# A change to a kernel

A Trainium2 kernel in raw Bass. Each change is traced through the code before it is run; then its result is given, and at the end why.

## The inputs

The reference program's inputs, by name, type and shape:

~~~text
r_bottom_output: float32 [512, 128]
ids: int32 [512, 26]
tbl_0: float32 [125000, 128]
tbl_1: float32 [12500, 128]
tbl_2: float32 [1250, 128]
tbl_3: float32 [1000, 128]
tbl_4: float32 [1000, 128]
tbl_5: float32 [1000, 128]
tbl_6: float32 [12500, 128]
tbl_7: float32 [1000, 128]
tbl_8: float32 [1000, 128]
tbl_9: float32 [1250, 128]
tbl_10: float32 [1000, 128]
tbl_11: float32 [12500, 128]
tbl_12: float32 [1250, 128]
tbl_13: float32 [1250, 128]
tbl_14: float32 [12500, 128]
tbl_15: float32 [12500, 128]
tbl_16: float32 [1250, 128]
tbl_17: float32 [1250, 128]
tbl_18: float32 [12500, 128]
tbl_19: float32 [12500, 128]
tbl_20: float32 [1000, 128]
tbl_21: float32 [1250, 128]
tbl_22: float32 [12500, 128]
tbl_23: float32 [1250, 128]
tbl_24: float32 [1000, 128]
tbl_25: float32 [1000, 128]
W_top1: float32 [479, 512]
b_top1: float32 [512]
W_top2: float32 [512, 256]
b_top2: float32 [256]
W_top3: float32 [256, 1]
~~~

## The kernel

This version passes the check below.

~~~python
import concourse.bass as bass
from concourse import mybir
from contextlib import ExitStack
B = 512
D = 128
TABLES = 26
FEATURES = TABLES + 1
TILES = B // 128
LAST = TILES - 1
GROUPS = 32
BANK_GROUPS = GROUPS // 2
ROWS = COLS = FEATURES - 1
KTILES = 4
FIRST = FEATURES - 4 * KTILES
MOVES = [
    (range(7, 11), 0, 10, 0, 14),
    (range(3, 7), 0, 6, 0, 24),
    (range(1, 3), 0, 2, 0, 30)]
BIAS_QUADRANT, BIAS_ROW = 3, 31
N1, N2 = 512, 256
K2 = N1 // 128
LOOKED_UP = [3, 4, 5, 7, 8, 10, 20, 24, 25]
LOOKED = len(LOOKED_UP)
VOCAB = 1000
VP = 125
VP_MAIN = VP // 16 * 16
VK = VOCAB // VP
FIRST_CHUNKS = 2
RING = 3
HOT_RING = 14
CHUNKS = KTILES + 1 + 2
CHUNK_RING = 2 * RING
SLOT_TABLE = [None] + LOOKED_UP + [f for f in range(TABLES) if f not in LOOKED_UP]
def parts_through(t):
    return t + 1 + sum(halved <= t for halved in (LAST - 1, LAST))
def dve_tiles(i):
    return VK - 1 - i % 2
def act_tiles_before(i):
    return i * VK - sum(dve_tiles(j) for j in range(i))
BANKS = [range(g, min(g + 4, FEATURES)) for g in range(LOOKED + 1, FEATURES, 4)]
def tower(nc, bottom, ids, hot_ids, tables, w1, w2, b2, w3, out):
    fp32, fp32r, i32 = mybir.dt.float32, mybir.dt.float32r, mybir.dt.int32
    ALU, ACT = mybir.AluOpType, mybir.ActivationFunctionType
    ctx = ExitStack()
    with ctx:
        def sb(name, shape, dt=fp32):
            return ctx.enter_context(nc.sbuf_tensor(name, shape, dt))
        def pb(name, shape):
            return ctx.enter_context(nc.psum_tensor(name, shape, fp32))
        def sem(name):
            return ctx.enter_context(nc.semaphore(name))
        idx = sb("idx", [128, TILES * TABLES], i32)
        hot = sb("hot", [128, RING, B], i32)
        row0 = sb("row0", [VP, 1], i32)
        row0f = sb("row0f", [VP, 1])
        minus_k = sb("minus_k", [VP, 2])
        tab = sb("tab", [128, RING, VK, D])
        tab_hi = sb("tab_hi", [VP, 2, VK, D], fp32r)
        tab_lo = sb("tab_lo", [VP, 2, VK, D], fp32r)
        square = sb("square", [VP, B])
        onehot = sb("onehot", [VP, HOT_RING, B], fp32r)
        bot = sb("bot", [128, TILES, D])
        emb = sb("emb", [128, 2, TABLES - LOOKED, D])
        embT = sb("embT", [128, TILES, 128, FEATURES])
        bot_hi = sb("bot_hi", [128, TILES, 128], fp32r)
        bot_lo = sb("bot_lo", [128, TILES, 128], fp32r)
        prod = sb("prod", [128, KTILES, 128])
        stage = sb("stage", [FIRST - 1, FIRST - 1, 128])
        prod_hi = sb("prod_hi", [128, KTILES, 128], fp32r)
        prod_lo = sb("prod_lo", [128, KTILES, 128], fp32r)
        w_hi = sb("w_hi", [128, CHUNKS, N1], fp32r)
        w_lo = sb("w_lo", [128, CHUNKS, N1], fp32r)
        b2s = sb("b2s", [1, N2])
        w3s = sb("w3s", [128, N2])
        b2_hi = sb("b2_hi", [1, N2], fp32r)
        b2_lo = sb("b2_lo", [1, N2], fp32r)
        ones = sb("ones", [128, 128])
        ones_r = sb("ones_r", [1, 128], fp32r)
        ident = sb("ident", [128, 128])
        h1 = sb("h1", [128, N1])
        h1T_hi = sb("h1T_hi", [128, K2, 128], fp32r)
        h1T_lo = sb("h1T_lo", [128, K2, 128], fp32r)
        h2w = sb("h2w", [128, N2])
        y = sb("y", [128, TILES])
        pT = [pb(f"pT{i}", [128, 512]) for i in range(2)]
        pG = [pb(f"pG{i}", [128, 2, 512]) for i in range(2)]
        pH1 = pb("pH1", [128, N1])
        pH2 = pb("pH2", [128, N2])
        s_ids = sem("s_ids")
        s_hotids = [sem(f"s_hotids{i}") for i in range(LOOKED)]
        s_tab = [sem(f"s_tab{i}") for i in range(LOOKED)]
        s_tab0_rest = sem("s_tab0_rest")
        s_bot = sem("s_bot")
        s_w = [sem(f"s_w{c}") for c in range(CHUNKS)]
        s_small = sem("s_small")
        s_b2 = sem("s_b2")
        s_ident0 = sem("s_ident0")
        s_ident = sem("s_ident")
        s_row0 = sem("s_row0")
        s_row0f = sem("s_row0f")
        s_rel = sem("s_rel")
        s_ones = sem("s_ones")
        s_prod1 = sem("s_prod1")
        s_row = [[sem(f"s_row{t}_{k}") for k in range(len(BANKS))] for t in range(TILES)]
        s_tabhi = sem("s_tabhi")
        s_tablo = sem("s_tablo")
        s_hotv = sem("s_hotv")
        s_sq = sem("s_sq")
        s_hota = sem("s_hota")
        s_look = sem("s_look")
        s_lookc = sem("s_lookc")
        s_bank = sem("s_bank")
        s_bankv = sem("s_bankv")
        s_banka = sem("s_banka")
        s_bothi = sem("s_bothi")
        s_botlo = sem("s_botlo")
        s_whi = sem("s_whi")
        s_wlo = sem("s_wlo")
        s_gram = sem("s_gram")
        s_gv = sem("s_gv")
        s_ga = sem("s_ga")
        s_stv = sem("s_stv")
        s_sta = sem("s_sta")
        s_moved = sem("s_moved")
        s_movedp = sem("s_movedp")
        s_phi = sem("s_phi")
        s_plo = sem("s_plo")
        s_l1 = sem("s_l1")
        s_h1 = sem("s_h1")
        s_h1p = sem("s_h1p")
        s_h1hi = sem("s_h1hi")
        s_h1lo = sem("s_h1lo")
        s_l2 = sem("s_l2")
        s_y = sem("s_y")
        s_out = sem("s_out")
        block = ctx.enter_context(nc.Block())
        w1_hi, w1_lo = w_hi[:, 0:KTILES + 1, :], w_lo[:, 0:KTILES + 1, :]
        w2_hi, w2_lo = (w[:, KTILES + 1:, :].rearrange("p c (k n) -> p (c k) n", n=N2) for w in (w_hi, w_lo))
        def bank_slots(t, i):
            slots = BANKS[i]
            return embT[:, t, :, slots[0]:slots[-1] + 1]
        def bank(t, i):
            return pT[(t * len(BANKS) + i) % 2][:, 0:128 * len(BANKS[i])].rearrange(
                "d (f p) -> d f p", p=128)
        def hot_rows(i, k):
            return onehot[:, (i * VK + k) % HOT_RING, :]
        def wait_hot_free(engine, i, k):
            if i * VK + k >= HOT_RING:
                engine.wait_ge(s_look, i * VK + k - HOT_RING + 1)
        def chunk(c):
            table = (LOOKED + (c % CHUNK_RING) // 2) % RING
            return tab[:, table, VK // 2 * (c % 2):VK // 2 * (c % 2 + 1), :].rearrange("p k d -> p (k d)")
        def even(t, i):
            return (t * len(BANKS) + i) % 2 == 0
        def gram_blocks(t):
            return pG[t % 2][:, :, 0:BANK_GROUPS * COLS].rearrange("p b (i c) -> p b i c", c=COLS)
        def h1_turned(t, half):
            return pG[t % 2][:, half, 0:256].rearrange("p (k b) -> p k b", b=128)
        def first_columns(copy, t, halves, quadrants):
            for s in quadrants:
                last = copy(stage[:, :, 64 * halves[0] + s:64 * (halves[-1] + 1):4].rearrange(
                                "p k (b i) -> p b i k", i=BANK_GROUPS),
                            gram_blocks(t)[32 * s:32 * s + FIRST - 1, halves[0]:halves[-1] + 1, :, 0:FIRST - 1])
            return last
        def last_columns(copy, t, halves, quadrants):
            for s in quadrants:
                for j in range(4):
                    first = FIRST + 4 * j
                    rows = first + 3
                    last = copy(prod[32 * j:32 * j + rows, :, 64 * halves[0] + s:64 * (halves[-1] + 1):4].rearrange(
                                    "p k (b i) -> p b i k", i=BANK_GROUPS),
                                gram_blocks(t)[32 * s:32 * s + rows, halves[0]:halves[-1] + 1, :, first - 1:first + 3])
            return last
        def h1_parts(t):
            if t < LAST:
                return [(pH1[:, :], slice(0, N1))]
            return [(pH1[:, 0:N1 // 2], slice(0, N1 // 2)), (pT[1][:, 0:N1 // 2], slice(N1 // 2, N1))]
        def move(engine, moved, columns, f0, f1, j, row):
            engine.dma_start(prod[32 * j + row:32 * j + row + f1 - f0, 0:len(columns), :],
                             stage[f0:f1, columns[0] - 1:columns[-1], :]).then_inc(moved, 16)
        @block.sync
        def _(sp):
            def load_table(i, p0, p1, k0, k1, loaded):
                sp.dma_start(tab[p0:p1, i % RING, k0:k1, :], tables[LOOKED_UP[i]].rearrange(
                    "(p k) d -> p k d", k=VK)[p0:p1, k0:k1, :]).then_inc(loaded, 16)
            def load_lookup(i):
                if i >= RING:
                    sp.wait_ge(s_look, (i - RING + 1) * VK)
                sp.dma_start(hot[:, i % RING, :], hot_ids[i:i + 1, :].broadcast_to([128, B])).then_inc(s_hotids[i], 16)
                load_table(i, 0, VP_MAIN, 0, VK, s_tab[i])
                load_table(i, VP_MAIN, VP, 0, VK, s_tab[i])
            def load_weights(c):
                if c < CHUNK_RING:
                    sp.wait_ge(s_look, (LOOKED - RING + c // 2 + 1) * VK)
                else:
                    sp.wait_ge(s_wlo, c - CHUNK_RING + 1)
                if c <= KTILES:
                    dst, src = chunk(c), w1[:, c, :]
                else:
                    dst = chunk(c).rearrange("p (k n) -> p k n", n=N2)
                    src = w2.rearrange("(k p) n -> p k n", p=128)[:, 2 * (c - KTILES - 1):2 * (c - KTILES), :]
                sp.dma_start(dst, src).then_inc(s_w[c], 16)
            sp.dma_start(idx[:, :], ids.rearrange("(p t) f -> p (t f)", t=TILES)).then_inc(s_ids, 16)
            load_table(0, 0, VP_MAIN, 0, VK // 2, s_tab[0])
            load_table(0, VP_MAIN, VP, 0, VK, s_tab[0])
            load_table(0, 0, VP_MAIN, VK // 2, VK, s_tab0_rest)
            sp.dma_start(bot[:, :, :], bottom.rearrange("(p t) d -> p t d", t=TILES)).then_inc(s_bot, 16)
            load_lookup(1)
            load_lookup(2)
            sp.dma_start(b2s[:, :], b2.unsqueeze(0)).then_inc(s_small, 16)
            sp.dma_start(w3s[:, :], w3.rearrange("n o -> o n").broadcast_to([128, N2])).then_inc(s_small, 16)
            for i in range(RING, LOOKED):
                load_lookup(i)
            for c in range(CHUNKS):
                load_weights(c)
            for t in range(TILES):
                sp.wait_ge(s_stv, parts_through(t))
                sp.wait_ge(s_sta, parts_through(t))
                if t > 0:
                    sp.wait_ge(s_phi, t)
                    sp.wait_ge(s_plo, t)
                for step in MOVES if t < LAST else MOVES[1:]:
                    move(sp, s_moved, *step)
            sp.wait_ge(s_y, TILES)
            sp.dma_start(out.rearrange("(p t) o -> p (t o)", t=TILES), y[:, :]).then_inc(s_out, 16)
            sp.wait_ge(s_out, 16)
        @block.gpsimd
        def _(pool):
            nc.gpsimd.iota(row0[:, :], [[0, 1]], base=0, channel_multiplier=VK).then_inc(s_row0, 1)
            nc.gpsimd.memset(ident[:, :], 0.0).then_inc(s_ident0, 1)
            pool.wait_ge(s_ident0, 1)
            nc.gpsimd.affine_select(out=ident[:, :], in_=ident[:, :], compare_op=ALU.not_equal, fill=1.0,
                                    base=0, pattern=[[-1, 128]], channel_multiplier=1).then_inc(s_ident, 1)
            pool.wait_ge(s_ids, 16)
            for t in range(TILES):
                for i, slots in enumerate(BANKS):
                    if t >= 2:
                        pool.wait_ge(s_bank, 1 + (t - 2) * len(BANKS) + i + 1)
                    for g in slots:
                        f = SLOT_TABLE[g]
                        c = t * TABLES + f
                        nc.gpsimd.indirect_dma_start(
                            out=emb[:, t % 2, g - LOOKED - 1, :], out_offset=None, in_=tables[f],
                            in_offset=bass.IndirectOffsetOnAxis(ap=idx[:, c:c + 1], axis=0),
                        ).then_inc(s_row[t][i], 16)
            pool.wait_ge(s_stv, parts_through(LAST))
            pool.wait_ge(s_sta, parts_through(LAST))
            pool.wait_ge(s_phi, LAST)
            pool.wait_ge(s_plo, LAST)
            move(nc.gpsimd, s_movedp, *MOVES[0])
        @block.vector
        def _(dve):
            def copy_bank(t, i):
                if even(t, i):
                    dve.wait_ge(s_bank, 1 + t * len(BANKS) + i + 1)
                    nc.vector.tensor_copy(bank_slots(t, i), bank(t, i).rearrange("d f p -> d p f")).then_inc(s_bankv, 1)
            def subtract(lo, whole, hi):
                return nc.vector.tensor_tensor(lo, whole, hi, ALU.subtract)
            def low_products(t):
                if t > 0:
                    dve.wait_ge(s_l1, t)
                dve.wait_ge(s_gv, parts_through(t))
                dve.wait_ge(s_phi, t + 1)
                subtract(prod_lo[:, :, :], prod[:, :, :], prod_hi[:, :, :]).then_inc(s_plo, 1)
            def copy_stage(t, halves=(0, 1)):
                dve.wait_ge(s_gram, 2 * t + halves[-1] + 1)
                if t > 0:
                    dve.wait_ge(s_moved, 16 * len(MOVES) * t)
                first_columns(nc.vector.tensor_copy, t, halves, (0, 1)).then_inc(s_stv, 1)
            def copy_products(t, halves=(0, 1)):
                if t == 0:
                    dve.wait_ge(s_prod1, 1)
                else:
                    dve.wait_ge(s_phi, t)
                    dve.wait_ge(s_plo, t)
                last_columns(nc.vector.tensor_copy, t, halves, (0, 1)).then_inc(s_gv, 1)
            def low_weights(c0, c1):
                for c in range(c0, c1):
                    dve.wait_ge(s_whi, c + 1)
                    subtract(w_lo[:, c, :], chunk(c), w_hi[:, c, :]).then_inc(s_wlo, 1)
            def low_h1(t):
                for half in range(2):
                    dve.wait_ge(s_h1hi, 2 * t + half + 1)
                    if t > 0:
                        dve.wait_ge(s_l2, t)
                    subtract(h1T_lo[:, 2 * half:2 * half + 2, :], h1_turned(t, half),
                             h1T_hi[:, 2 * half:2 * half + 2, :]).then_inc(s_h1lo, 1)
            def layer3(t):
                dve.wait_ge(s_l2, t + 1)
                if t > 0:
                    dve.wait_ge(s_y, t)
                nc.vector.scalar_tensor_tensor(out=h2w[:, :], in0=pH2[:, :], scalar=0.0, in1=w3s[:, :],
                                               op0=ALU.max, op1=ALU.mult, accum_out=y[:, t:t + 1]).then_inc(s_y, 1)
            for m in range(2):
                nc.vector.memset(minus_k[:, m:m + 1], -float(VK - 2 + m))
            nc.vector.memset(ones[:, :], 1.0).then_inc(s_ones, 1)
            dve.wait_ge(s_row0, 1)
            nc.vector.tensor_copy(row0f[:, :], row0[:, :]).then_inc(s_row0f, 1)
            dve.wait_ge(s_row0f, 1)
            for i in range(LOOKED):
                dve.wait_ge(s_hotids[i], 16)
                nc.vector.tensor_scalar(hot[0:VP, i % RING, :], hot[0:VP, i % RING, :], row0f[:, :], None,
                                        ALU.subtract).then_inc(s_rel, 1)
                dve.wait_ge(s_rel, i + 1)
                for k in range(dve_tiles(i)):
                    wait_hot_free(dve, i, k)
                    nc.vector.tensor_scalar(hot_rows(i, k), hot[0:VP, i % RING, :], float(k), None,
                                            ALU.is_equal).then_inc(s_hotv, 1)
                dve.wait_ge(s_tabhi, i + 2)
                if i >= 2:
                    dve.wait_ge(s_look, (i - 1) * VK)
                subtract(tab_lo[:, i % 2, :, :], tab[0:VP, i % RING, :, :], tab_hi[:, i % 2, :, :]).then_inc(s_tablo, 1)
                if 2 <= i < 2 + len(BANKS):
                    copy_bank(0, i - 2)
            low_weights(0, FIRST_CHUNKS)
            for i in range(LOOKED - 2, len(BANKS)):
                copy_bank(0, i)
            dve.wait_ge(s_bothi, 1)
            subtract(bot_lo[:, :, :], embT[:, :, :, 0], bot_hi[:, :, :]).then_inc(s_botlo, 1)
            dve.wait_ge(s_small, 32)
            nc.vector.tensor_copy(ones_r[:, :], ones[0:1, :]).then_inc(s_b2, 1)
            nc.vector.tensor_copy(b2_hi[:, :], b2s[:, :]).then_inc(s_b2, 1)
            dve.wait_ge(s_b2, 2)
            subtract(b2_lo[:, :], b2s[:, :], b2_hi[:, :]).then_inc(s_b2, 1)
            copy_bank(1, 0)
            copy_bank(1, 1)
            low_weights(2, 3)
            copy_bank(1, 2)
            copy_bank(1, 3)
            low_weights(3, 4)
            copy_bank(1, 4)
            low_weights(4, KTILES + 1)
            copy_stage(0)
            copy_bank(2, 0)
            copy_bank(2, 1)
            copy_products(0)
            low_products(0)
            copy_stage(1)
            low_weights(KTILES + 1, CHUNKS)
            copy_products(1)
            copy_bank(2, 2)
            low_h1(0)
            copy_bank(2, 3)
            copy_bank(2, 4)
            low_products(1)
            layer3(0)
            copy_stage(2, [0])
            copy_products(2, [0])
            copy_stage(2, [1])
            copy_products(2, [1])
            copy_bank(3, 0)
            copy_bank(3, 1)
            low_h1(1)
            low_products(2)
            copy_bank(3, 2)
            layer3(1)
            copy_bank(3, 3)
            copy_bank(3, 4)
            copy_stage(3, [0])
            copy_products(3, [0])
            low_h1(2)
            copy_stage(3, [1])
            copy_products(3, [1])
            layer3(2)
            low_products(3)
            low_h1(3)
            layer3(3)
        @block.scalar
        def _(act):
            def copy_bank(t, i):
                if not even(t, i):
                    act.wait_ge(s_bank, 1 + t * len(BANKS) + i + 1)
                    nc.scalar.copy(bank_slots(t, i), bank(t, i).rearrange("d f p -> d p f")).then_inc(s_banka, 1)
            def start_lookup(i):
                if i >= 2:
                    act.wait_ge(s_look, (i - 1) * VK)
                step = VK // 2 if i == 0 else VK
                for k in range(0, VK, step):
                    if k == 0:
                        act.wait_ge(s_tab[i], 32)
                    else:
                        act.wait_ge(s_tab0_rest, 16)
                    nc.scalar.copy(tab_hi[:, i % 2, k:k + step, :], tab[0:VP, i % RING, k:k + step, :]).then_inc(s_tabhi, 1)
                act.wait_ge(s_rel, i + 1)
                for k in range(dve_tiles(i), VK):
                    n = act_tiles_before(i) + k - dve_tiles(i)
                    if n > 0:
                        act.wait_ge(s_hota, n)
                    nc.scalar.activation(square[:, :], hot[0:VP, i % RING, :], ACT.Square,
                                         bias=minus_k[:, k - VK + 2:k - VK + 3]).then_inc(s_sq, 1)
                    act.wait_ge(s_sq, n + 1)
                    wait_hot_free(act, i, k)
                    nc.scalar.activation(hot_rows(i, k), square[:, :], ACT.Relu,
                                         bias=ones[0:VP, 0:1], scale=-1.0).then_inc(s_hota, 1)
            def high_weights(c0, c1):
                for c in range(c0, c1):
                    act.wait_ge(s_w[c], 16)
                    nc.scalar.copy(w_hi[:, c, :], chunk(c)).then_inc(s_whi, 1)
            def high_products(t):
                if t > 0:
                    act.wait_ge(s_l1, t)
                act.wait_ge(s_gv, parts_through(t))
                act.wait_ge(s_ga, parts_through(t))
                act.wait_ge(s_moved, 16 * (len(MOVES) * (t + 1) - (t == LAST)))
                if t == LAST:
                    act.wait_ge(s_movedp, 16)
                nc.scalar.copy(prod_hi[:, :, :], prod[:, :, :]).then_inc(s_phi, 1)
            def copy_stage(t, halves=(0, 1)):
                act.wait_ge(s_gram, 2 * t + halves[-1] + 1)
                if t > 0:
                    act.wait_ge(s_moved, 16 * len(MOVES) * t)
                first_columns(nc.scalar.copy, t, halves, (2, 3)).then_inc(s_sta, 1)
            def copy_products(t, halves=(0, 1)):
                if t == 0:
                    act.wait_ge(s_prod1, 1)
                else:
                    act.wait_ge(s_phi, t)
                    act.wait_ge(s_plo, t)
                last_columns(nc.scalar.copy, t, halves, (2, 3)).then_inc(s_ga, 1)
            def relu(t, halves=(0, 1)):
                for half in halves:
                    act.wait_ge(s_l1, t + 1 if t < LAST else t + 1 + half)
                    if t > 0:
                        act.wait_ge(s_h1p, 2 * (t - 1) + half + 1)
                    cols = slice(N1 // 2 * half, N1 // 2 * (half + 1))
                    psum = pH1[:, cols] if t < LAST else h1_parts(t)[half][0]
                    nc.scalar.activation(h1[:, cols], psum, ACT.Relu).then_inc(s_h1, 1)
            def high_h1(t, halves=(0, 1)):
                for half in halves:
                    act.wait_ge(s_h1p, 2 * t + half + 1)
                    if t > 0:
                        act.wait_ge(s_l2, t)
                    nc.scalar.copy(h1T_hi[:, 2 * half:2 * half + 2, :], h1_turned(t, half)).then_inc(s_h1hi, 1)
            act.wait_ge(s_ones, 1)
            nc.scalar.copy(prod[:, :, :], ones[:, :].unsqueeze(1).broadcast_to([128, KTILES, 128])).then_inc(s_prod1, 1)
            act.wait_ge(s_prod1, 1)
            act.dma_start(hot[:, 0, :], hot_ids[0:1, :].broadcast_to([128, B])).then_inc(s_hotids[0], 16)
            start_lookup(0)
            for i in range(LOOKED):
                if i + 1 < LOOKED:
                    start_lookup(i + 1)
                else:
                    high_weights(0, FIRST_CHUNKS)
                if i == 0:
                    act.wait_ge(s_bank, 1)
                    nc.scalar.copy(embT[:, :, :, 0], pT[1][:, :].rearrange("d (t p) -> d t p", p=128)).then_inc(s_banka, 1)
                act.wait_ge(s_look, (i + 1) * VK)
                nc.scalar.copy(embT[:, :, :, 1 + i], pG[i % 2][:, 0, :].rearrange(
                    "d (t p) -> d t p", p=128)).then_inc(s_lookc, 1)
                if 0 < i <= len(BANKS):
                    copy_bank(0, i - 1)
            act.wait_ge(s_banka, 1)
            nc.scalar.copy(bot_hi[:, :, :], embT[:, :, :, 0]).then_inc(s_bothi, 1)
            copy_bank(1, 0)
            copy_bank(1, 1)
            high_weights(2, 3)
            copy_bank(1, 2)
            copy_bank(1, 3)
            high_weights(3, 4)
            copy_bank(1, 4)
            high_weights(4, KTILES + 1)
            copy_stage(0)
            copy_bank(2, 0)
            copy_bank(2, 1)
            copy_products(0)
            high_products(0)
            copy_stage(1)
            high_weights(KTILES + 1, CHUNKS)
            copy_products(1)
            relu(0)
            copy_bank(2, 2)
            high_h1(0)
            copy_bank(2, 3)
            high_products(1)
            copy_bank(2, 4)
            copy_stage(2, [0])
            copy_products(2, [0])
            copy_stage(2, [1])
            copy_products(2, [1])
            relu(1)
            copy_bank(3, 0)
            copy_bank(3, 1)
            high_h1(1)
            high_products(2)
            copy_bank(3, 2)
            copy_bank(3, 3)
            copy_bank(3, 4)
            relu(2)
            copy_stage(3, [0])
            copy_products(3, [0])
            high_h1(2)
            copy_stage(3, [1])
            copy_products(3, [1])
            high_products(3)
            for half in range(2):
                relu(3, [half])
                high_h1(3, [half])
        @block.tensor
        def _(pe):
            def transpose_bank(t, i):
                slots = BANKS[i]
                pe.wait_ge(s_row[t][i], 16 * len(slots))
                n = (t * len(BANKS) + i) // 2
                if not even(t, i):
                    pe.wait_ge(s_banka, 1 + n)
                elif n > 0:
                    pe.wait_ge(s_bankv, n)
                for m, g in enumerate(slots):
                    last = nc.tensor.transpose(bank(t, i)[:, m, :], emb[:, t % 2, g - LOOKED - 1, :], ident[:, :])
                last.then_inc(s_bank, 1)
            def gram(t, half):
                if half == 0:
                    copied = (t + 1) * len(BANKS)
                    pe.wait_ge(s_bankv, (copied + 1) // 2)
                    pe.wait_ge(s_banka, 1 + copied // 2)
                for i in range(BANK_GROUPS):
                    for s in range(4):
                        p = 4 * (half * BANK_GROUPS + i) + s
                        last = nc.tensor.matmul(gram_blocks(t)[32 * s:32 * s + ROWS, half, i, :],
                                                embT[:, t, p, 0:ROWS], embT[:, t, p, 1:FEATURES], start=True, stop=True)
                last.then_inc(s_gram, 1)
            def high_terms(psum, a_hi, b_hi, b_lo, start, ready):
                for k in range(b_hi.shape[1]):
                    ready(k)
                    nc.tensor.matmul(psum, a_hi[:, k, :], b_hi[:, k, :], start=start and k == 0, stop=False)
                    nc.tensor.matmul(psum, a_hi[:, k, :], b_lo[:, k, :], start=False, stop=False)
            def low_terms(psum, a_lo, b_hi, stop, ready):
                K = b_hi.shape[1]
                for k in range(K):
                    ready(k)
                    last = nc.tensor.matmul(psum, a_lo[:, k, :], b_hi[:, k, :], start=False, stop=stop and k == K - 1)
                return last
            def layer1_bottom(t):
                if t == 0:
                    pe.wait_ge(s_wlo, KTILES + 1)
                    pe.wait_ge(s_bothi, 1)
                    pe.wait_ge(s_botlo, 1)
                else:
                    pe.wait_ge(s_h1, 2 * t)
                for psum, cols in h1_parts(t):
                    high_terms(psum, bot_hi[:, t:t + 1, :], w1_hi[:, KTILES:, cols], w1_lo[:, KTILES:, cols], True,
                               lambda k: None)
                    low_terms(psum, bot_lo[:, t:t + 1, :], w1_hi[:, KTILES:, cols], False, lambda k: None)
            def layer1_high(t, part, ks=range(KTILES)):
                psum, cols = part
                k0, k1 = ks[0], ks[-1] + 1
                high_terms(psum, prod_hi[:, k0:k1, :], w1_hi[:, k0:k1, cols], w1_lo[:, k0:k1, cols], False,
                           lambda k: pe.wait_ge(s_phi, t + 1))
            def layer1_low(t, part):
                psum, cols = part
                low_terms(psum, prod_lo, w1_hi[:, 0:KTILES, cols], True,
                          lambda k: pe.wait_ge(s_plo, t + 1)).then_inc(s_l1, 1)
            def layer1_products(t):
                for part in h1_parts(t):
                    layer1_high(t, part)
                    layer1_low(t, part)
            def transpose_h1(t, halves=(0, 1)):
                for half in halves:
                    pe.wait_ge(s_h1, 2 * t + half + 1)
                    for n in range(2):
                        col = 128 * (2 * half + n)
                        last = nc.tensor.transpose(h1_turned(t, half)[:, n, :], h1[:, col:col + 128], ident[:, :])
                    last.then_inc(s_h1p, 1)
            def layer2_high(t, half):
                if half == 0:
                    if t == 0:
                        pe.wait_ge(s_wlo, CHUNKS)
                        pe.wait_ge(s_b2, 3)
                    else:
                        pe.wait_ge(s_y, t)
                    nc.tensor.matmul(pH2[:, :], ones_r[:, :], b2_hi[:, :], start=True, stop=False)
                    nc.tensor.matmul(pH2[:, :], ones_r[:, :], b2_lo[:, :], start=False, stop=False)
                tiles = slice(2 * half, 2 * half + 2)
                high_terms(pH2[:, :], h1T_hi[:, tiles, :], w2_hi[:, tiles, :], w2_lo[:, tiles, :], False,
                           lambda k: pe.wait_ge(s_h1hi, 2 * t + half + 1))
            def layer2_low(t, half):
                tiles = slice(2 * half, 2 * half + 2)
                last = low_terms(pH2[:, :], h1T_lo[:, tiles, :], w2_hi[:, tiles, :], half == 1,
                                 lambda k: pe.wait_ge(s_h1lo, 2 * t + half + 1))
                if half == 1:
                    last.then_inc(s_l2, 1)
            def layer2(t):
                for half in range(2):
                    layer2_high(t, half)
                for half in range(2):
                    layer2_low(t, half)
            for i in range(LOOKED):
                if i >= 2:
                    pe.wait_ge(s_lookc, i - 1)
                for k in range(VK):
                    pe.wait_ge(s_tabhi, i + 1 if i == 0 and k < VK // 2 else i + 2)
                    if k < dve_tiles(i):
                        pe.wait_ge(s_hotv, i * VK - act_tiles_before(i) + k + 1)
                    else:
                        pe.wait_ge(s_hota, act_tiles_before(i) + k - dve_tiles(i) + 1)
                    nc.tensor.matmul(pG[i % 2][:, 0, :], tab_hi[:, i % 2, k, :], hot_rows(i, k),
                                     start=(k == 0), stop=False)
                pe.wait_ge(s_tablo, i + 1)
                for k in range(VK):
                    nc.tensor.matmul(pG[i % 2][:, 0, :], tab_lo[:, i % 2, k, :], hot_rows(i, k),
                                     start=False, stop=(k == VK - 1)).then_inc(s_look, 1)
                if i == 0:
                    pe.wait_ge(s_ident, 1)
                    pe.wait_ge(s_bot, 16)
                    for t in range(TILES):
                        last = nc.tensor.transpose(pT[1][:, 128 * t:128 * (t + 1)], bot[:, t, :], ident[:, :])
                    last.then_inc(s_bank, 1)
                elif i <= len(BANKS):
                    transpose_bank(0, i - 1)
            transpose_bank(1, 0)
            transpose_bank(1, 1)
            pe.wait_ge(s_lookc, LOOKED)
            gram(0, 0)
            transpose_bank(1, 2)
            transpose_bank(1, 3)
            transpose_bank(1, 4)
            gram(0, 1)
            transpose_bank(2, 0)
            transpose_bank(2, 1)
            gram(1, 0)
            layer1_bottom(0)
            gram(1, 1)
            layer1_products(0)
            transpose_bank(2, 2)
            transpose_h1(0)
            transpose_bank(2, 3)
            layer2(0)
            transpose_bank(2, 4)
            gram(2, 0)
            layer1_bottom(1)
            gram(2, 1)
            layer1_products(1)
            transpose_bank(3, 0)
            transpose_bank(3, 1)
            transpose_h1(1)
            layer2(1)
            transpose_bank(3, 2)
            layer1_bottom(2)
            whole, = h1_parts(2)
            layer1_high(2, whole, range(0, 2))
            transpose_bank(3, 3)
            layer1_high(2, whole, range(2, 3))
            transpose_bank(3, 4)
            layer1_high(2, whole, range(3, 4))
            layer1_low(2, whole)
            gram(3, 0)
            transpose_h1(2)
            gram(3, 1)
            layer2(2)
            layer1_bottom(3)
            first, second = h1_parts(3)
            layer1_high(3, first)
            layer1_low(3, first)
            layer1_high(3, second)
            transpose_h1(3, [0])
            layer1_low(3, second)
            layer2_high(3, 0)
            transpose_h1(3, [1])
            layer2_low(3, 0)
            layer2_high(3, 1)
            layer2_low(3, 1)
def weight_rows():
    import numpy as np
    zero = FEATURES * (FEATURES - 1) // 2 + D + 1
    feature = [0] + [f + 1 for f in SLOT_TABLE[1:]]
    rows = np.full((4, 32, KTILES + 1), zero)
    place = {(f, g): ((g - FIRST) // 4, f, (g - FIRST) % 4) for g in range(FIRST, FEATURES) for f in range(g)}
    for columns, f0, f1, j, row in MOVES:
        place.update({(f, g): (j, row + f - f0, k) for k, g in enumerate(columns) for f in range(f0, min(f1, g))})
    for (f, g), at in place.items():
        a, b = sorted((feature[f], feature[g]))
        rows[at] = a * (2 * FEATURES - a - 1) // 2 + b - a - 1
    rows[BIAS_QUADRANT, BIAS_ROW, 0] = zero - 1
    rows = rows.reshape(128, KTILES + 1)
    rows[:, KTILES] = zero - 1 - D + np.arange(D)
    return rows
def kernel(**inputs):
    import numpy as np
    import concourse.bacc as bacc
    from concourse import mybir
    from concourse.bass_utils import run_bass_kernel_spmd as run
    nc = bacc.Bacc("TRN2", target_bir_lowering=False, num_devices=1)
    w1 = np.asarray(inputs["W_top1"])
    b1 = np.asarray(inputs["b_top1"])
    ids = np.asarray(inputs["ids"])
    arrays = {"bottom": inputs["r_bottom_output"], "ids": ids}
    arrays["hot_ids"] = ids.reshape(128, TILES, TABLES).transpose(2, 1, 0)[LOOKED_UP].reshape(LOOKED, B)
    arrays.update({f"tbl_{f}": inputs[f"tbl_{f}"] for f in range(TABLES)})
    arrays["w1"] = np.concatenate([w1, b1[None], np.zeros_like(b1[None])])[weight_rows()]
    arrays.update({"w2": inputs["W_top2"], "b2": inputs["b_top2"], "w3": inputs["W_top3"]})
    arrays = {name: np.ascontiguousarray(a) for name, a in arrays.items()}
    aps = {name: nc.dram_tensor(name, a.shape, mybir.dt.from_np(a.dtype), kind="ExternalInput").ap()
           for name, a in arrays.items()}
    out = nc.dram_tensor("out", (B, 1), mybir.dt.float32, kind="ExternalOutput").ap()
    tower(nc, aps["bottom"], aps["ids"], aps["hot_ids"], [aps[f"tbl_{f}"] for f in range(TABLES)],
          aps["w1"], aps["w2"], aps["b2"], aps["w3"], out)
    r = run(nc, [arrays], core_ids=[0])
    return r.results[0]["out"]
~~~

## The check

Each version is built for the chip and then run in the instruction-level simulator with its race detector on. The run must end, and the outputs must be finite and agree with the reference within bounds. A version can fail by a data race, a semaphore race, a deadlock, NaN or inf, wrong values, a read of memory that it has not written, or a refusal by the build. The simulator fills memory that was never written with NaN and refuses most reads of bytes that still belong to an earlier tile. The race detector takes semaphore waits and drains, with what follows from them, as order. Queue order serves between TensorE's matmuls and transposes, except in the row-tile case below; on another engine it does not order a compute instruction's write after an earlier compute instruction's read, whatever the distance. It also counts as data races, when nothing orders them, two engines on one PSUM bank and 32-partition quadrant, reads included; two matmuls from different row tiles of one tiling mode into one bank and quadrant; and two Pool instructions in which different Q7 cores both read or both write the same 16 partitions, the cores being counted from each operand's start partition. A wait on an engine's compute instruction covers its earlier compute instructions. Most reads of SBUF or PSUM bytes last written under another tensor's name are refused, padding included.

## Change 1, to the kernel above

~~~diff
--- before.py
+++ after.py
@@ -31,8 +31,8 @@
 CHUNKS = KTILES + 1 + 2
 CHUNK_RING = 2 * RING
 SLOT_TABLE = [None] + LOOKED_UP + [f for f in range(TABLES) if f not in LOOKED_UP]
-def parts_through(t):
-    return t + 1 + sum(halved <= t for halved in (LAST - 1, LAST))
+LAST_PARTS = 2
+SHIFTS = 16 + 4 * len(MOVES)
 def dve_tiles(i):
     return VK - 1 - i % 2
 def act_tiles_before(i):
@@ -64,8 +64,9 @@
         embT = sb("embT", [128, TILES, 128, FEATURES])
         bot_hi = sb("bot_hi", [128, TILES, 128], fp32r)
         bot_lo = sb("bot_lo", [128, TILES, 128], fp32r)
-        prod = sb("prod", [128, KTILES, 128])
-        stage = sb("stage", [FIRST - 1, FIRST - 1, 128])
+        prod = sb("prod", [128, 4, KTILES, GROUPS])
+        pairs = sb("pairs", [128, COLS, GROUPS])
+        stage = sb("stage", [FIRST - 1, 4, FIRST - 1, GROUPS])
         prod_hi = sb("prod_hi", [128, KTILES, 128], fp32r)
         prod_lo = sb("prod_lo", [128, KTILES, 128], fp32r)
         w_hi = sb("w_hi", [128, CHUNKS, N1], fp32r)
@@ -119,6 +120,8 @@
         s_gram = sem("s_gram")
         s_gv = sem("s_gv")
         s_ga = sem("s_ga")
+        s_pairv = sem("s_pairv")
+        s_paira = sem("s_paira")
         s_stv = sem("s_stv")
         s_sta = sem("s_sta")
         s_moved = sem("s_moved")
@@ -156,28 +159,30 @@
             return pG[t % 2][:, :, 0:BANK_GROUPS * COLS].rearrange("p b (i c) -> p b i c", c=COLS)
         def h1_turned(t, half):
             return pG[t % 2][:, half, 0:256].rearrange("p (k b) -> p k b", b=128)
-        def first_columns(copy, t, halves, quadrants):
+        def gram_half(t, half):
+            return (pairs[:, :, BANK_GROUPS * half:BANK_GROUPS * (half + 1)],
+                    gram_blocks(t)[:, half, :, :].rearrange("p i c -> p c i"))
+        def first_columns(copy, half, quadrants):
             for s in quadrants:
-                last = copy(stage[:, :, 64 * halves[0] + s:64 * (halves[-1] + 1):4].rearrange(
-                                "p k (b i) -> p b i k", i=BANK_GROUPS),
-                            gram_blocks(t)[32 * s:32 * s + FIRST - 1, halves[0]:halves[-1] + 1, :, 0:FIRST - 1])
+                last = copy(stage[:, s, :, BANK_GROUPS * half:BANK_GROUPS * (half + 1)].rearrange("p k i -> p i k"),
+                            gram_blocks(LAST)[32 * s:32 * s + FIRST - 1, half, :, 0:FIRST - 1])
             return last
-        def last_columns(copy, t, halves, quadrants):
+        def last_columns(copy, half, quadrants):
             for s in quadrants:
                 for j in range(4):
                     first = FIRST + 4 * j
                     rows = first + 3
-                    last = copy(prod[32 * j:32 * j + rows, :, 64 * halves[0] + s:64 * (halves[-1] + 1):4].rearrange(
-                                    "p k (b i) -> p b i k", i=BANK_GROUPS),
-                                gram_blocks(t)[32 * s:32 * s + rows, halves[0]:halves[-1] + 1, :, first - 1:first + 3])
+                    last = copy(prod[32 * j:32 * j + rows, s, :, BANK_GROUPS * half:BANK_GROUPS * (half + 1)].rearrange(
+                                    "p k i -> p i k"),
+                                gram_blocks(LAST)[32 * s:32 * s + rows, half, :, first - 1:first + 3])
             return last
         def h1_parts(t):
             if t < LAST:
                 return [(pH1[:, :], slice(0, N1))]
             return [(pH1[:, 0:N1 // 2], slice(0, N1 // 2)), (pT[1][:, 0:N1 // 2], slice(N1 // 2, N1))]
         def move(engine, moved, columns, f0, f1, j, row):
-            engine.dma_start(prod[32 * j + row:32 * j + row + f1 - f0, 0:len(columns), :],
-                             stage[f0:f1, columns[0] - 1:columns[-1], :]).then_inc(moved, 16)
+            engine.dma_start(prod[32 * j + row:32 * j + row + f1 - f0, :, 0:len(columns), :],
+                             stage[f0:f1, :, columns[0] - 1:columns[-1], :]).then_inc(moved, 16)
         @block.sync
         def _(sp):
             def load_table(i, p0, p1, k0, k1, loaded):
@@ -213,14 +218,29 @@
                 load_lookup(i)
             for c in range(CHUNKS):
                 load_weights(c)
-            for t in range(TILES):
-                sp.wait_ge(s_stv, parts_through(t))
-                sp.wait_ge(s_sta, parts_through(t))
-                if t > 0:
+            for t in range(LAST):
+                sp.wait_ge(s_paira, t + 1)
+                sp.wait_ge(s_pairv, t + 1)
+                if t == 0:
+                    sp.wait_ge(s_prod1, 1)
+                else:
                     sp.wait_ge(s_phi, t)
                     sp.wait_ge(s_plo, t)
-                for step in MOVES if t < LAST else MOVES[1:]:
-                    move(sp, s_moved, *step)
+                for s in range(4):
+                    for j in range(4):
+                        first = FIRST + 4 * j
+                        rows = first + 3
+                        sp.dma_start(prod[32 * j:32 * j + rows, s, :, :],
+                                     pairs[32 * s:32 * s + rows, first - 1:first + 3, :]).then_inc(s_moved, 16)
+                    for columns, f0, f1, j, row in MOVES:
+                        sp.dma_start(prod[32 * j + row:32 * j + row + f1 - f0, s, 0:len(columns), :],
+                                     pairs[32 * s + f0:32 * s + f1, columns[0] - 1:columns[-1], :]).then_inc(s_moved, 16)
+            sp.wait_ge(s_stv, LAST_PARTS)
+            sp.wait_ge(s_sta, LAST_PARTS)
+            sp.wait_ge(s_phi, LAST)
+            sp.wait_ge(s_plo, LAST)
+            for step in MOVES[1:]:
+                move(sp, s_moved, *step)
             sp.wait_ge(s_y, TILES)
             sp.dma_start(out.rearrange("(p t) o -> p (t o)", t=TILES), y[:, :]).then_inc(s_out, 16)
             sp.wait_ge(s_out, 16)
@@ -243,8 +263,8 @@
                             out=emb[:, t % 2, g - LOOKED - 1, :], out_offset=None, in_=tables[f],
                             in_offset=bass.IndirectOffsetOnAxis(ap=idx[:, c:c + 1], axis=0),
                         ).then_inc(s_row[t][i], 16)
-            pool.wait_ge(s_stv, parts_through(LAST))
-            pool.wait_ge(s_sta, parts_through(LAST))
+            pool.wait_ge(s_stv, LAST_PARTS)
+            pool.wait_ge(s_sta, LAST_PARTS)
             pool.wait_ge(s_phi, LAST)
             pool.wait_ge(s_plo, LAST)
             move(nc.gpsimd, s_movedp, *MOVES[0])
@@ -259,21 +279,23 @@
             def low_products(t):
                 if t > 0:
                     dve.wait_ge(s_l1, t)
-                dve.wait_ge(s_gv, parts_through(t))
+                if t == LAST:
+                    dve.wait_ge(s_gv, LAST_PARTS)
                 dve.wait_ge(s_phi, t + 1)
-                subtract(prod_lo[:, :, :], prod[:, :, :], prod_hi[:, :, :]).then_inc(s_plo, 1)
-            def copy_stage(t, halves=(0, 1)):
-                dve.wait_ge(s_gram, 2 * t + halves[-1] + 1)
+                subtract(prod_lo[:, :, :].rearrange("p k (s i) -> p k s i", s=4), prod[:, :, :, :].rearrange("p s k i -> p k s i"),
+                         prod_hi[:, :, :].rearrange("p k (s i) -> p k s i", s=4)).then_inc(s_plo, 1)
+            def copy_gram(t):
+                dve.wait_ge(s_gram, 2 * t + 2)
                 if t > 0:
-                    dve.wait_ge(s_moved, 16 * len(MOVES) * t)
-                first_columns(nc.vector.tensor_copy, t, halves, (0, 1)).then_inc(s_stv, 1)
-            def copy_products(t, halves=(0, 1)):
-                if t == 0:
-                    dve.wait_ge(s_prod1, 1)
-                else:
-                    dve.wait_ge(s_phi, t)
-                    dve.wait_ge(s_plo, t)
-                last_columns(nc.vector.tensor_copy, t, halves, (0, 1)).then_inc(s_gv, 1)
+                    dve.wait_ge(s_moved, 16 * SHIFTS * t)
+                nc.vector.tensor_copy(*gram_half(t, 1)).then_inc(s_pairv, 1)
+            def copy_stage(half):
+                dve.wait_ge(s_gram, 2 * LAST + half + 1)
+                first_columns(nc.vector.tensor_copy, half, (0, 1)).then_inc(s_stv, 1)
+            def copy_products(half):
+                dve.wait_ge(s_phi, LAST)
+                dve.wait_ge(s_plo, LAST)
+                last_columns(nc.vector.tensor_copy, half, (0, 1)).then_inc(s_gv, 1)
             def low_weights(c0, c1):
                 for c in range(c0, c1):
                     dve.wait_ge(s_whi, c + 1)
@@ -330,24 +352,19 @@
             low_weights(3, 4)
             copy_bank(1, 4)
             low_weights(4, KTILES + 1)
-            copy_stage(0)
+            copy_gram(0)
             copy_bank(2, 0)
             copy_bank(2, 1)
-            copy_products(0)
             low_products(0)
-            copy_stage(1)
+            copy_gram(1)
             low_weights(KTILES + 1, CHUNKS)
-            copy_products(1)
             copy_bank(2, 2)
             low_h1(0)
             copy_bank(2, 3)
             copy_bank(2, 4)
             low_products(1)
             layer3(0)
-            copy_stage(2, [0])
-            copy_products(2, [0])
-            copy_stage(2, [1])
-            copy_products(2, [1])
+            copy_gram(2)
             copy_bank(3, 0)
             copy_bank(3, 1)
             low_h1(1)
@@ -356,11 +373,11 @@
             layer3(1)
             copy_bank(3, 3)
             copy_bank(3, 4)
-            copy_stage(3, [0])
-            copy_products(3, [0])
+            copy_stage(0)
+            copy_products(0)
             low_h1(2)
-            copy_stage(3, [1])
-            copy_products(3, [1])
+            copy_stage(1)
+            copy_products(1)
             layer3(2)
             low_products(3)
             low_h1(3)
@@ -399,24 +416,27 @@
             def high_products(t):
                 if t > 0:
                     act.wait_ge(s_l1, t)
-                act.wait_ge(s_gv, parts_through(t))
-                act.wait_ge(s_ga, parts_through(t))
-                act.wait_ge(s_moved, 16 * (len(MOVES) * (t + 1) - (t == LAST)))
-                if t == LAST:
+                if t < LAST:
+                    act.wait_ge(s_moved, 16 * SHIFTS * (t + 1))
+                else:
+                    act.wait_ge(s_gv, LAST_PARTS)
+                    act.wait_ge(s_ga, LAST_PARTS)
+                    act.wait_ge(s_moved, 16 * (SHIFTS * LAST + len(MOVES) - 1))
                     act.wait_ge(s_movedp, 16)
-                nc.scalar.copy(prod_hi[:, :, :], prod[:, :, :]).then_inc(s_phi, 1)
-            def copy_stage(t, halves=(0, 1)):
-                act.wait_ge(s_gram, 2 * t + halves[-1] + 1)
+                nc.scalar.copy(prod_hi[:, :, :].rearrange("p k (s i) -> p k s i", s=4),
+                               prod[:, :, :, :].rearrange("p s k i -> p k s i")).then_inc(s_phi, 1)
+            def copy_gram(t):
+                act.wait_ge(s_gram, 2 * t + 1)
                 if t > 0:
-                    act.wait_ge(s_moved, 16 * len(MOVES) * t)
-                first_columns(nc.scalar.copy, t, halves, (2, 3)).then_inc(s_sta, 1)
-            def copy_products(t, halves=(0, 1)):
-                if t == 0:
-                    act.wait_ge(s_prod1, 1)
-                else:
-                    act.wait_ge(s_phi, t)
-                    act.wait_ge(s_plo, t)
-                last_columns(nc.scalar.copy, t, halves, (2, 3)).then_inc(s_ga, 1)
+                    act.wait_ge(s_moved, 16 * SHIFTS * t)
+                nc.scalar.copy(*gram_half(t, 0)).then_inc(s_paira, 1)
+            def copy_stage(half):
+                act.wait_ge(s_gram, 2 * LAST + half + 1)
+                first_columns(nc.scalar.copy, half, (2, 3)).then_inc(s_sta, 1)
+            def copy_products(half):
+                act.wait_ge(s_phi, LAST)
+                act.wait_ge(s_plo, LAST)
+                last_columns(nc.scalar.copy, half, (2, 3)).then_inc(s_ga, 1)
             def relu(t, halves=(0, 1)):
                 for half in halves:
                     act.wait_ge(s_l1, t + 1 if t < LAST else t + 1 + half)
@@ -432,7 +452,7 @@
                         act.wait_ge(s_l2, t)
                     nc.scalar.copy(h1T_hi[:, 2 * half:2 * half + 2, :], h1_turned(t, half)).then_inc(s_h1hi, 1)
             act.wait_ge(s_ones, 1)
-            nc.scalar.copy(prod[:, :, :], ones[:, :].unsqueeze(1).broadcast_to([128, KTILES, 128])).then_inc(s_prod1, 1)
+            nc.scalar.copy(prod[:, :, :, :].rearrange("p s k i -> p s (k i)"), ones[:, :].unsqueeze(1).broadcast_to([128, 4, KTILES * GROUPS])).then_inc(s_prod1, 1)
             act.wait_ge(s_prod1, 1)
             act.dma_start(hot[:, 0, :], hot_ids[0:1, :].broadcast_to([128, B])).then_inc(s_hotids[0], 16)
             start_lookup(0)
@@ -459,24 +479,19 @@
             high_weights(3, 4)
             copy_bank(1, 4)
             high_weights(4, KTILES + 1)
-            copy_stage(0)
+            copy_gram(0)
             copy_bank(2, 0)
             copy_bank(2, 1)
-            copy_products(0)
             high_products(0)
-            copy_stage(1)
+            copy_gram(1)
             high_weights(KTILES + 1, CHUNKS)
-            copy_products(1)
             relu(0)
             copy_bank(2, 2)
             high_h1(0)
             copy_bank(2, 3)
             high_products(1)
             copy_bank(2, 4)
-            copy_stage(2, [0])
-            copy_products(2, [0])
-            copy_stage(2, [1])
-            copy_products(2, [1])
+            copy_gram(2)
             relu(1)
             copy_bank(3, 0)
             copy_bank(3, 1)
@@ -486,11 +501,11 @@
             copy_bank(3, 3)
             copy_bank(3, 4)
             relu(2)
-            copy_stage(3, [0])
-            copy_products(3, [0])
+            copy_stage(0)
+            copy_products(0)
             high_h1(2)
-            copy_stage(3, [1])
-            copy_products(3, [1])
+            copy_stage(1)
+            copy_products(1)
             high_products(3)
             for half in range(2):
                 relu(3, [half])
@@ -515,7 +530,7 @@
                     pe.wait_ge(s_banka, 1 + copied // 2)
                 for i in range(BANK_GROUPS):
                     for s in range(4):
-                        p = 4 * (half * BANK_GROUPS + i) + s
+                        p = GROUPS * s + half * BANK_GROUPS + i
                         last = nc.tensor.matmul(gram_blocks(t)[32 * s:32 * s + ROWS, half, i, :],
                                                 embT[:, t, p, 0:ROWS], embT[:, t, p, 1:FEATURES], start=True, stop=True)
                 last.then_inc(s_gram, 1)
~~~

### Trace

1. The hunks in order.
 - Constants: `parts_through` goes; `LAST_PARTS = 2` and `SHIFTS = 16 + 4 * 3 = 28` come.
 - SBUF: `prod` becomes [128, 4, 4, 32], `stage` [10, 4, 10, 32]; `pairs` [128, 26, 32] is new.
 - Semaphores: `s_pairv` and `s_paira` are added.
 - Helpers: `gram_half` is new; `first_columns` and `last_columns` serve only the last tile; `move` gets the new layout.
 - SP: for t = 0..2, 28 DMAs per tile from `pairs` to `prod`; the last tile keeps `stage` with `MOVES[1:]`.
 - Pool: waits `LAST_PARTS`.
 - DVE: `copy_gram(t)` copies PSUM half 1; `low_products` reads `prod` permuted; the call order changes.
 - ACT: `copy_gram(t)` copies half 0; `high_products` waits on `s_moved`; the ones fill is reshaped.
 - PE: `p = GROUPS * s + half * BANK_GROUPS + i`.

2. Does SBUF still fit? `prod` stays at 2048 B and `stage` at 4*10*32*4 = 5120 B. `pairs` adds 26*32*4 = 3328 B. The large items are embT 55296, w_hi and w_lo 28672, onehot 28672, emb 17408, tab with hi and lo 28672. With the rest the sum is about 200900 B. The Trainium skill's SBUF page gives about 208 KiB usable, 212992 B, so over 11 KiB remains.

3. Is the batch order consistent? Group i of half h in quadrant s is example 32s + 16h + i. `prod[.., s, k, 16h+i]` is read as "p s k i -> p k s i" into "p k (s i)", giving column 32s + 16h + i. For s=0, h=0, i=0 that is 0; for s=2, h=1, i=3 it is 83; the last is 96+16+15 = 127. `bot_hi` uses p itself. The orders agree.

4. Do the DMAs cover `prod` rightly? For j=0, first=11, rows=14, partitions 0..13, source columns 10..13. For j=3, first=23, rows=26, partitions 96..121, columns 22..25. The moves land on 14..23, 24..29 and 30..31, clear of 0..13. The first move has columns 6..9 of `pairs`, four k values; the second has columns 2..5; the third 0..1. No two destinations overlap. Row 127 keeps the ones for the bias. The destination steps one partition in dim 0 only, so the shapes are legal.

5. Can `s_moved` be met early or by mixed increments? Tile t sends 28*16 = 448. `high_products(0)` waits 448, `(1)` 896, `(2)` 1344. Tile 1's DMAs wait `s_paira` 2 and `s_pairv` 2, and both `copy_gram(1)` calls first wait `s_moved` 448. So each wait needs every DMA of its tile and nothing later can contribute. The last is 1344 + 32 = 1376, with `s_movedp` apart. This closes.

6. Is overwriting `prod` ordered after its readers? SP waits `s_phi, t` and `s_plo, t` for t > 0 and `s_prod1` for t = 0. `low_products(t)` waits `s_phi, t + 1`, which follows `s_moved`. For the last tile both copy functions wait `s_phi, LAST` and `s_plo, LAST`; SP waits the same before `stage` moves. `pairs` is rewritten only after `s_moved, 16 * SHIFTS * t`. Ordered throughout.

7. Could ACT and DVE meet in one bank, or meet PE? `pG[t % 2]` is [128, 2, 512] fp32, so half 0 and half 1 are separate 2 KiB banks. ACT takes half 0 after `s_gram` 2t+1 while PE may write half 1; DVE takes half 1 after 2t+2. Later overwrites by `transpose_h1(t)` follow `s_h1`, hence `s_l1`, `s_phi`, `s_moved` and both pair copies. No conflict appears.

8. Can a cycle form? For t=0, PE's `gram(0, 1)` needs nothing from the pair copies; the copies feed SP, SP feeds `high_products(0)`, then `low_products(0)`, then `layer1_products(0)`. On ACT, `copy_gram(1)` needs only `gram(1, 0)`, which PE issues before `layer1_products(0)`. DVE's `copy_gram(1)` needs `gram(1, 1)`, also before it. For t=2, `copy_gram(2)` needs `gram(2, 1)` and the t=1 moves; these depend on `high_products(1)`'s `s_l1, 1` only for prod_hi. No cycle.

9. Who wrote every byte the new copies read? `gram_half` reads `gram_blocks(t)[:, half, :, :]`, all 128 partitions, 16*26 = 416 columns. PE writes `gram_blocks(t)[32 * s:32 * s + ROWS, half, i, :]` with ROWS = 26: partitions 0..25, 32..57, 64..89, 96..121. Partitions 26..31, 58..63, 90..95 and 122..127 are not named. The old copies read at most `32 * s + rows`, 26 rows, so they stayed inside.

10. For half 0, does some earlier write cover those rows? The lookups write `pG[i % 2][:, 0, :]`, all 128 partitions and 512 columns, for both pG tensors (i = 0..8). Same name, finite bytes, and 416 is below 512. ACT's half 0 reads only written memory.

11. For half 1? The writers of `pG[x][:, 1, :]` are `gram(t, 1)` and `h1_turned(t, 1)`. `transpose_h1(0)` is the first full-partition write, and it needs `s_h1`, so `relu(0)`, so `high_products(0)`, so DVE's `copy_gram(0)` already done. Hence at DVE `copy_gram(0)` rows 26..31 of each quadrant in the second bank of pG[0] were never written. The PSUM page says an M-row matmul leaves the inactive partitions of a quadrant untouched in data; the bit alone is set. The read meets the fill value. For t=1 the same holds for pG[1].

12. Would it be harmless downstream? The DMAs take at most `32 * s + rows` with rows ≤ 26, so these rows of `pairs` never reach `prod`, and the output would not carry them. The read itself still happens in `nc.vector.tensor_copy(*gram_half(t, 1))`, and the check fails a read of memory not written.

13. The rest shows ordered accesses and consistent values. The fault met first, on every schedule, is DVE's `copy_gram(0)` reading 24 unwritten partitions of pG[0]'s second bank. The forecast is a failure by unwritten PSUM read; NaN on the way is the nearest alternative naming.

Verdict before the run: it reads memory that it has not written, or goes out of bounds (chance of passing: 7 in 100).

### Result

The version read memory that it had not written, or went out of bounds.

~~~text
RuntimeError: Attempt to read data for psum tensor pG0 (id: 3) accessed memory that's partially uninitialized
~~~

## Trying a fix

Step 11 found this: `pG0` is the tensor named, half 1 the part, and DVE's `copy_gram(0)` the likely reader. Both `pG` tensors need their second bank filled before `gram`. A DVE memset supplies that and keeps each half's single copy.

~~~diff
--- before.py
+++ after.py
@@ -316,4 +316,5 @@
             for m in range(2):
                 nc.vector.memset(minus_k[:, m:m + 1], -float(VK - 2 + m))
+                nc.vector.memset(pG[m][:, 1, :], 0.0)
             nc.vector.memset(ones[:, :], 1.0).then_inc(s_ones, 1)
             dve.wait_ge(s_row0, 1)
~~~

The two memsets write every byte that `gram_half(t, 1)` reads. `gram(0, 0)` waits on `s_bankv`, raised by later DVE copies, so the fills precede all PE writes to those banks; lookups use half 0. Matmuls with `start=True` clear bits, not data. The main risk is a second fault in the permuted copies or DMA layout, though orders and counts recheck well. Chance of passing: 87 in 100.

The patched version passed the check.

The pass bears out the forecast: with the second banks of both `pG` tensors filled, no second fault shows, though the patched version was not run on a chip. The added zeros in the unnamed rows are never used, so the patch only quiets the check and leaves the outputs as they were. It keeps one copy per half, at the price of two more Vector instructions. Four copies per half, each stopping at `ROWS` = 26 rows of its quadrant, would be another place to mend; they would give up the single copy. No run tested the fill of `pG1` alone.

## Why change 1 failed

The deciding rule is the check's, on reading memory that was never written; the Trainium skill's PSUM page adds that a matmul leaves a quadrant's inactive partitions untouched in data. Before the change the copies' own row limit, `32 * s + rows`, kept them inside what the matmuls had written. By the code only the checker objects: the DMAs stop at the same limit, so a chip's stale rows would reach no output (not run).

The trace in hindsight. Step 11 decided it, after step 9 counted the unnamed partitions and step 10 cleared half 0. Step 8 has two false statements, neither changing its result. "ACT, `copy_gram(1)` needs only `gram(1, 0)`": it also waits for `s_moved` at 16 * 28 = 448, already met by `high_products(0)` ahead of it on that engine. "these depend on `high_products(1)`'s `s_l1, 1`": the tile 1 moves wait for `s_phi` 1 and `s_plo` 1, which tile 0's products raise, and for `s_paira` and `s_pairv` 2. The patched version passed with the new order, layout and buffers unchanged, which settles those doubts for the simulator.

To carry over. When row-limited copies are merged into one that spans more partitions, compare its partitions and columns (in PSUM bank by bank) with everything written there before the first read, even if the extra rows are never used later.
